# A change to a kernel

A Trainium2 kernel in Tile for eight cores. Each change is traced through the code before it is run; then its result is given, and at the end why.

## The inputs

From the reference program:

~~~python
kernel_name = 'mk_prb_d1_jaxref_r2_24aaca'
_drawn_inputs = setup_float32
def setup_float32(seed: int=0):
    np.random.seed(seed)
    _w = jnp.asarray
    def _L0_attn_setup():
        import jax, jax.numpy as jnp
        import numpy as np
        EMB = 512
        HEADS = 16
        HEAD_DIM = EMB // HEADS
        key = jax.random.key(0)
        ks = jax.random.split(key, 5)
        B, N = (2, 1024)
        x = jax.random.normal(ks[0], (B, N, EMB), dtype=jnp.float32)
        lim_qkv = 1.0 / np.sqrt(EMB)
        qkv_w = jax.random.uniform(ks[1], (3 * EMB, EMB), minval=-lim_qkv, maxval=lim_qkv, dtype=jnp.float32)
        qkv_b = jax.random.uniform(ks[2], (3 * EMB,), minval=-lim_qkv, maxval=lim_qkv, dtype=jnp.float32)
        proj_w = jax.random.uniform(ks[3], (EMB, EMB), minval=-lim_qkv, maxval=lim_qkv, dtype=jnp.float32)
        proj_b = jax.random.uniform(ks[4], (EMB,), minval=-lim_qkv, maxval=lim_qkv, dtype=jnp.float32)
        return {'x': x, 'qkv_w': qkv_w, 'qkv_b': qkv_b, 'proj_w': proj_w, 'proj_b': proj_b}
    _L0_attn_in = _L0_attn_setup()
    def _L0_ffn_setup():
        import jax, jax.numpy as jnp
        import numpy as np
        TOP_K = 2
        key = jax.random.key(0)
        ks = jax.random.split(key, 6)
        B, S, D, E = (8, 2048, 512, 8)
        s = 1.0 / np.sqrt(D)
        return {'x': jax.random.normal(ks[0], (B, S, D), dtype=jnp.float32), 'Wr': jax.random.normal(ks[1], (D, E), dtype=jnp.float32) * s, 'br': jnp.zeros((E,), dtype=jnp.float32), 'W1': jax.random.normal(ks[2], (E, D, D), dtype=jnp.float32) * s, 'b1': jnp.zeros((E, D), dtype=jnp.float32), 'W2': jax.random.normal(ks[3], (E, D, D), dtype=jnp.float32) * s, 'b2': jnp.zeros((E, D), dtype=jnp.float32)}
    _L0_ffn_in = _L0_ffn_setup()
    _d = {'L0_attn_x': _L0_attn_in['x'], 'L0_attn_qkv_w': _L0_attn_in['qkv_w'], 'L0_attn_qkv_b': _L0_attn_in['qkv_b'], 'L0_attn_proj_w': _L0_attn_in['proj_w'], 'L0_attn_proj_b': _L0_attn_in['proj_b'], 'L0_ffn_Wr': _L0_ffn_in['Wr'], 'L0_ffn_br': _L0_ffn_in['br'], 'L0_ffn_W1': _L0_ffn_in['W1'], 'L0_ffn_b1': _L0_ffn_in['b1'], 'L0_ffn_W2': _L0_ffn_in['W2'], 'L0_ffn_b2': _L0_ffn_in['b2']}
    _x0 = _d['L0_attn_x']
    _d['L0_attn_x'] = jax.random.normal(jax.random.fold_in(jax.random.key(0), 1), (4, 2048, 512), dtype=_x0.dtype)
    del _x0
    return _d
def setup_float32(seed=0):
    import zlib
    import numpy as np
    out = dict(_drawn_inputs(seed))
    spreads = {'L0_ffn_br': (0.0, 0.1), 'L0_ffn_b1': (0.0, 0.1), 'L0_ffn_b2': (0.0, 0.1)}
    factors = {'L0_attn_qkv_w': 3.531, 'L0_attn_qkv_b': 4.175, 'L0_attn_proj_b': 3.037}
    for name, (base, spread) in spreads.items():
        noise = np.random.default_rng([zlib.crc32(name.encode()), seed]).standard_normal(out[name].shape)
        drawn = base * np.exp(spread * noise) if base else spread * noise
        out[name] = jnp.asarray(drawn.astype(out[name].dtype))
    for name, factor in factors.items():
        out[name] = (out[name] * factor).astype(out[name].dtype)
    return out
def setup_inputs():
    return {k: jnp.asarray(v).astype(jnp.bfloat16) for k, v in setup_float32(0).items()}
~~~

## The kernel

This version passes the check below.

~~~python
import concourse.bass as bass
import concourse.tile as tile
from contextlib import ExitStack
from concourse import masks, mybir
F32 = mybir.dt.float32
BF16 = mybir.dt.bfloat16
I32 = mybir.dt.int32
U32 = mybir.dt.uint32
AF = mybir.ActivationFunctionType
ALU = mybir.AluOpType
AX = mybir.AxisListType
ACT = mybir.EngineType.Activation
PE = mybir.EngineType.PE
DVE = mybir.EngineType.DVE
PSUM = bass.MemoryType.PSUM
D = 512
OWN = 1024
QC = 256
EPS = 1e-5
SCALE = 32 ** -0.5
GAMMA = 70.0
def input_shard_spec():
    return {"L0_attn_x": (("core_a", "core_b"), None, None)}
def kernel(tc: tile.TileContext, ins: dict, outs: list) -> None:
    nc = tc.nc
    ins = {k: v[tuple(slice(None) for _ in v.shape)] for k, v in ins.items()}
    x = ins["L0_attn_x"]
    qkv_w, qkv_b = ins["L0_attn_qkv_w"], ins["L0_attn_qkv_b"]
    proj_w, proj_b = ins["L0_attn_proj_w"], ins["L0_attn_proj_b"]
    Wr, br = ins["L0_ffn_Wr"], ins["L0_ffn_br"]
    W1, b1 = ins["L0_ffn_W1"], ins["L0_ffn_b1"]
    W2, b2 = ins["L0_ffn_W2"], ins["L0_ffn_b2"]
    out = outs[0][:, :, :].flatten_outer_dims()
    pid = nc.sync.partition_id()
    half = pid % 2
    base_own = nc.sync.snap(half * OWN)
    base_oth = nc.sync.snap(OWN - half * OWN)
    with ExitStack() as st:
        st.enter_context(tc.manual_schedule(engines={PE, ACT, DVE}))
        const = st.enter_context(tc.tile_pool(name="const", bufs=1))
        work = st.enter_context(tc.tile_pool(name="work", bufs=2))
        lnp = st.enter_context(tc.tile_pool(name="lnp", bufs=3))
        pp = st.enter_context(tc.tile_pool(name="pp", bufs=4))
        pap = st.enter_context(tc.tile_pool(name="pap", bufs=4))
        shp = st.enter_context(tc.tile_pool(name="shp", bufs=1))
        qp = st.enter_context(tc.tile_pool(name="qp", bufs=6))
        xt = [const.tile([128, 2, D], BF16, name=f"x{i}") for i in range(4)]
        xt += [shp.tile([128, 2, D], BF16, name=f"x{i}", offset=16 * 1024 + (i - 4) * 2048) for i in range(4, 8)]
        def load_x(eng, i, bases):
            src = x[0, bass.ds(bases[i // 4] + (i % 4) * 256, 256), :]
            eng.dma_start(out=xt[i][:], in_=src.rearrange("(t p) d -> p t d", p=128))
        qw_v = qkv_w.rearrange("(b p) d -> p b d", p=128)
        wraw = shp.tile([128, 12, D], BF16, name="wraw", offset=0)
        praw = shp.tile([128, 4, D], BF16, name="praw", offset=12 * 1024)
        bases = [base_own, base_oth]
        nc.scalar.dma_start(out=wraw[:, 4, :], in_=qw_v[:, 4, :])
        for i in range(8):
            load_x(nc.sync, i, bases)
        epst = const.tile([128, 1], F32, name="epst")
        nc.gpsimd.memset(epst[:], EPS)
        warm = const.tile([128, 1], F32, name="warm")
        nc.scalar.activation(warm[:], epst[:], AF.Sqrt)
        ident = const.tile([128, 128], BF16, name="ident")
        masks.make_identity(nc, ident[:])
        qb = const.tile([128, 12], BF16, name="qb")
        nc.scalar.dma_start(out=qb[:], in_=qkv_b.rearrange("(b p) -> p b", p=128))
        nc.scalar.dma_start(out=wraw[:, 0, :], in_=qw_v[:, 0, :])
        for b in (8, 9):
            nc.scalar.dma_start(out=wraw[:, b, :], in_=qw_v[:, b, :])
        bvb = const.tile([128, D], BF16, name="bvb")
        nc.scalar.dma_start(out=bvb[:], in_=qkv_b[1024:1536].unsqueeze(0).broadcast_to([128, D]))
        x0r = const.tile([1, D], BF16, name="x0r")
        nc.sync.dma_start(out=x0r[:], in_=x[0, 0:1, :])
        x0c = const.tile([128, 4], BF16, name="x0c")
        nc.sync.dma_start(out=x0c[:], in_=x[0, 0, :].rearrange("(k p) -> p k", p=128))
        wr = const.tile([128, 4, 8], BF16, name="wr")
        nc.sync.dma_start(out=wr[:], in_=Wr.rearrange("(k p) e -> p k e", p=128))
        brr = const.tile([1, 8], BF16, name="brr")
        nc.sync.dma_start(out=brr[:], in_=br.unsqueeze(0))
        for g in range(1, 4):
            for part in range(3):
                if part < 2 or g > 1:
                    nc.sync.dma_start(out=wraw[:, part * 4 + g, :], in_=qw_v[:, part * 4 + g, :])
        nc.sync.dma_start(out=praw[:], in_=proj_w.rearrange("(b p) d -> p b d", p=128))
        onesb = const.tile([128, 128], BF16, name="onesb")
        nc.gpsimd.memset(onesb[:], 1.0)
        halves = const.tile([128, 32], BF16, name="halves")
        nc.gpsimd.memset(halves[:], 0.5)
        selr = const.tile([128, 128], BF16, name="selr")
        nc.gpsimd.memset(selr[:], 0.0)
        blk = const.tile([128, 128], BF16, name="blk")
        nc.gpsimd.memset(blk[:], 0.0)
        for j in range(4):
            nc.gpsimd.memset(selr[32 * j:32 * j + 1, :], 1.0)
            nc.gpsimd.memset(blk[32 * j:32 * j + 32, 32 * j:32 * j + 32], 1.0)
        sel3 = const.tile([3, 128], BF16, name="sel3")
        nc.gpsimd.memset(sel3[:], 1.0)
        nc.gpsimd.memset(sel3[0:1, :], 2.0)
        qbf = const.tile([128, 8], F32, name="qbf")
        xnT = [const.tile([128, 4, 256], BF16, name=f"xnT{i}") for i in range(8)]
        xn, mvs, sds = {}, {}, {}
        def ln_stats(i):
            st6 = lnp.tile([128, 2, 6], F32, name="st6")
            mvs[i] = lnp.tile([128, 2, 2], F32, name="mv")
            sds[i] = lnp.tile([128, 2], F32, name="sd")
            for t in range(2):
                nc.vector.bn_stats(st6[:, t, :], xt[i][:, t, :])
                nc.vector.bn_aggr(mvs[i][:, t, :], st6[:, t, :])
        def ln_sqrt(i):
            nc.scalar.activation(sds[i][:], mvs[i][:, :, 1], AF.Sqrt, bias=epst[:])
        def ln_apply(i):
            rs = lnp.tile([128, 2], F32, name="rs")
            nm = lnp.tile([128, 2], F32, name="nm")
            nc.vector.reciprocal(rs[:], sds[i][:])
            nc.vector.scalar_tensor_tensor(nm[:], mvs[i][:, :, 0], -1.0, rs[:], op0=ALU.mult, op1=ALU.mult)
            xn[i] = lnp.tile([128, 2, D], BF16, name="xn")
            nc.gpsimd.tensor_scalar(xn[i][:, 0, :], xt[i][:, 0, :], rs[:, 0:1], nm[:, 0:1], op0=ALU.mult, op1=ALU.add)
            nc.gpsimd.tensor_scalar(xn[i][:, 1, :], xt[i][:, 1, :], rs[:, 1:2], nm[:, 1:2], op0=ALU.mult, op1=ALU.add)
        def transpose_pair(ps, i):
            for t in range(2):
                for k in range(4):
                    nc.tensor.transpose(ps[:, k, t * 128:t * 128 + 128], xn[i][:, t, k * 128:k * 128 + 128], ident[:])
            yield
            nc.scalar.copy(xnT[i][:], ps)
        wT = const.tile([128, 12, 4, 128], BF16, name="wT")
        pT = const.tile([128, 4, D], BF16, name="pT")
        def w_transpose(ps, blks, cp):
            ps = ps.rearrange("p (j k c) -> p j k c", j=2, k=4)
            for j, b in enumerate(blks):
                for k in range(4):
                    nc.tensor.transpose(ps[:, j, k, :], wraw[:, b, k * 128:k * 128 + 128], ident[:])
            yield
            for j, b in enumerate(blks):
                cp(wT[:, b], ps[:, j])
        def p_transpose(ps, k0):
            ps = ps.rearrange("p (k c) -> p k c", k=2)
            for k in range(2):
                for b in range(4):
                    nc.tensor.transpose(ps[:, k, b * 128:b * 128 + 128], praw[:, b, (k0 + k) * 128:(k0 + k) * 128 + 128], ident[:])
            yield
            nc.vector.tensor_copy(pT[:, k0:k0 + 2, :], ps)
        QT, CR, sqq = {}, {}, {}
        KT = [[const.tile([128, 512], BF16, name=f"KT{g}_{i}") for i in range(4)] for g in range(4)]
        V = [[const.tile([128, 2, 256], BF16, name=f"V{g}_{i}") for i in range(8)] for g in range(2)]
        kmx = [const.tile([128, 8], F32, name=f"kmx{g}") for g in range(4)]
        k2 = [const.tile([128, 1], F32, name=f"k2_{g}") for g in range(4)]
        sqk = {}
        def q_proj(ps, c, g):
            for k in range(4):
                nc.tensor.matmul(ps, wT[:, g, k, :], xnT[c][:, k, :], start=k == 0, stop=k == 3)
            yield
            QT[c, g] = qp.tile([128, QC], BF16, name="QT")
            nc.vector.tensor_scalar(QT[c, g][:], ps, qbf[:, g:g + 1], None, op0=ALU.add)
            sqq[c, g] = work.tile([128, QC], BF16, name="sqq")
            nc.gpsimd.tensor_tensor(sqq[c, g][:], QT[c, g][:], QT[c, g][:], op=ALU.mult)
        def q_shift(ps, c, g):
            nc.tensor.matmul(ps, blk[:], sqq[c, g][:], start=True, stop=True)
            yield
            b = work.tile([128, QC], F32, name="qn")
            nc.vector.tensor_scalar(b[:], ps, k2[g][:], None, op0=ALU.mult)
            nc.vector.tensor_scalar(b[:].bitcast(I32), b[:].bitcast(I32), 1, None, op0=ALU.logical_shift_right)
            nc.vector.tensor_scalar(b[:].bitcast(I32), b[:].bitcast(I32), float(0x1FC00100), None, op0=ALU.add)
            CR[c, g] = qp.tile([128, QC], BF16, name="CR")
            nc.vector.tensor_scalar(CR[c, g][:], b[:], -1.01 / SCALE, GAMMA / SCALE, op0=ALU.mult, op1=ALU.add)
        def k_proj(ps, g, i, on_act=False):
            for k in range(4):
                nc.tensor.matmul(ps, wT[:, 4 + g, k, :], xnT[i][:, k, :], start=k == 0, stop=k == 3)
            yield
            dst = KT[g][i // 2][:, (i % 2) * 256:(i % 2) * 256 + 256]
            if on_act:
                nc.scalar.activation(dst, ps, AF.Identity, bias=qbf[:, 4 + g:5 + g])
            else:
                nc.vector.tensor_scalar(dst, ps, qbf[:, 4 + g:5 + g], None, op0=ALU.add)
            if not on_act:
                k_sq(g, i)
        def k_sq(g, i):
            dst = KT[g][i // 2][:, (i % 2) * 256:(i % 2) * 256 + 256]
            sqk[g, i] = work.tile([128, 256], BF16, name="sqk", bufs=4)
            nc.gpsimd.tensor_tensor(sqk[g, i][:], dst, dst, op=ALU.mult)
        def k_norm(ps, g, i):
            nc.tensor.matmul(ps, blk[:], sqk[g, i][:], start=True, stop=True)
            yield
            nc.vector.tensor_reduce(kmx[g][:, i:i + 1], ps, op=ALU.max, axis=AX.X)
            if i == 7:
                k_max(g)
        def k_max(g):
            nc.vector.tensor_reduce(k2[g][:], kmx[g][:], op=ALU.max, axis=AX.X)
            nc.vector.tensor_scalar(k2[g][:], k2[g][:], SCALE * SCALE, None, op0=ALU.mult)
        def v_proj(ps, gp, i, on_act=False):
            ps = ps.rearrange("p (t c) -> p t c", t=2)
            w = wT[:, 8 + 2 * gp:10 + 2 * gp].rearrange("p g k c -> p k g c")
            for t in range(2):
                for k in range(4):
                    nc.tensor.matmul(ps[:, t, :].rearrange("p (g c) -> p g c", g=2), xnT[i][:, k, t * 128:t * 128 + 128], w[:, k],
                                     start=k == 0, stop=k == 3)
            yield
            if on_act:
                nc.scalar.copy(V[gp][i][:], ps)
                nc.gpsimd.tensor_tensor(V[gp][i][:], V[gp][i][:], bvb[:, gp * 256:gp * 256 + 256].unsqueeze(1).broadcast_to([128, 2, 256]),
                                        op=ALU.add)
                return
            nc.vector.tensor_tensor(V[gp][i][:], ps, bvb[:, gp * 256:gp * 256 + 256].unsqueeze(1).broadcast_to([128, 2, 256]),
                                    op=ALU.add)
        def routing(ps):
            st6 = const.tile([1, 6], F32, name="r_st")
            mv = const.tile([1, 2], F32, name="r_mv")
            rs = const.tile([1, 1], F32, name="r_rs")
            nc.vector.bn_stats(st6[:], x0r[:])
            nc.vector.bn_aggr(mv[:], st6[:])
            nc.scalar.activation(rs[:], mv[:, 1:2], AF.Sqrt, bias=epst[0:1, :])
            nc.vector.reciprocal(rs[:], rs[:])
            for k in range(4):
                nc.tensor.matmul(ps[0:1, 0:8], x0c[:, k:k + 1], wr[:, k, :], start=k == 0, stop=k == 3)
            for k in range(4):
                nc.tensor.matmul(ps[0:1, 8:16], onesb[:, 0:1], wr[:, k, :], start=k == 0, stop=k == 3)
            yield
            d = const.tile([1, 16], F32, name="r_d")
            nc.vector.tensor_copy(d[:], ps[0:1, 0:16])
            t1 = const.tile([1, 8], F32, name="r_t1")
            nc.vector.tensor_scalar(t1[:], d[:, 8:16], mv[:, 0:1], None, op0=ALU.mult)
            nc.vector.tensor_tensor(t1[:], d[:, 0:8], t1[:], op=ALU.subtract)
            nc.vector.tensor_scalar(t1[:], t1[:], rs[:], None, op0=ALU.mult)
            sc = const.tile([1, 8], F32, name="r_sc")
            nc.vector.tensor_tensor(sc[:], t1[:], brr[:], op=ALU.add)
            mx = const.tile([1, 8], F32, name="r_mx")
            ix = const.tile([1, 8], U32, name="r_ix")
            nc.vector.max(mx[:], sc[:])
            nc.vector.max_index(ix[:], mx[:], sc[:])
            load_experts(ix)
        w1t = [const.tile([128, 4, D], BF16, name=f"w1_{e}") for e in range(2)]
        w2t = [const.tile([128, 4, D], BF16, name=f"w2_{e}") for e in range(2)]
        b1t = [const.tile([128, 4], BF16, name=f"b1_{e}") for e in range(2)]
        b1f = [const.tile([128, 4], F32, name=f"b1f_{e}") for e in range(2)]
        brow = const.tile([3, D], BF16, name="brow")
        def load_experts(ix):
            nc.sync.dma_start(out=brow[0:1, :], in_=proj_b.unsqueeze(0))
            rr = [nc.sync.value_load(ix[0:1, e:e + 1], min_val=0, max_val=7) for e in range(2)]
            for e in range(2):
                nc.sync.dma_start(out=w1t[e][:], in_=W1[bass.ds(rr[e], 1), :, :].rearrange("o (k p) f -> p (o k) f", p=128))
                nc.sync.dma_start(out=b1t[e][:], in_=b1[bass.ds(rr[e], 1), :].rearrange("o (k p) -> p (o k)", p=128))
            for e in range(2):
                nc.sync.dma_start(out=w2t[e][:], in_=W2[bass.ds(rr[e], 1), :, :].rearrange("o (k p) f -> p (o k) f", p=128))
                nc.sync.dma_start(out=brow[1 + e:2 + e, :], in_=b2[bass.ds(rr[e], 1), :])
        HT = [const.tile([128, 2, 2, 4, 128], BF16, name=f"HT{c}") for c in range(4)]
        def ffn1(ps, e, h2, c):
            ps = ps.rearrange("p (h t q) -> p h t q", h=2, t=2)
            if h2 == 0 and c == 0:
                nc.vector.tensor_copy(b1f[e][:], b1t[e][:])
            for h in range(2):
                hb = 2 * h2 + h
                for k in range(4):
                    nc.tensor.matmul(ps[:, h].rearrange("p t q -> p (t q)"), w1t[e][:, k, hb * 128:hb * 128 + 128], xnT[c][:, k, :],
                                     start=k == 0, stop=k == 3)
            yield
            for h in range(2):
                hb = 2 * h2 + h
                nc.vector.tensor_scalar(HT[c][:, :, e, hb, :], ps[:, h], b1f[e][:, hb:hb + 1], None, op0=ALU.add)
        def gelu(c):
            sl = HT[c][:].rearrange("p a b c d -> p (a b c d)")
            nc.scalar.activation(sl, sl, AF.Gelu)
        def res(c, t):
            return HT[c][:, t].rearrange("p a b c -> p (a b c)").bitcast(F32)
        def ffn2(ps, c, t, part):
            if part == 0:
                nc.tensor.matmul(ps, sel3[:], brow[:], start=True, stop=False)
            for k in range(4):
                nc.tensor.matmul(ps, HT[c][:, t, part, k, :], w2t[part][:, k, :], start=False, stop=part == 1 and k == 3)
            yield
            if part == 1:
                nc.vector.scalar_tensor_tensor(res(c, t), ps, 0.5, xt[c][:, t, :], op0=ALU.mult, op1=ALU.add)
        OT = [const.tile([128, 4, QC], BF16, name=f"OT{c}") for c in range(4)]
        T2 = const.tile([128, QC], F32, name="T2")
        nc.gpsimd.memset(T2[:], 0.0)
        Pt, PA, S = {}, {}, {}
        def qk(n, c, g, i):
            S[n] = [psS.tile([128, 2, 512], F32, name="S") for _ in range(2)]
            for j in range(4):
                sl = slice(32 * j, 32 * j + 32)
                nc.tensor.matmul(S[n][j // 2][:, j % 2, :].rearrange("p (b q) -> p b q", b=2), selr[sl, :],
                                 CR[c, g][sl, :].unsqueeze(1).broadcast_to([32, 2, QC]),
                                 start=True, stop=False, skip_group_check=True)
            for kb in range(2):
                for j in range(4):
                    sl = slice(32 * j, 32 * j + 32)
                    o = (i % 2) * 256 + kb * 128
                    nc.tensor.matmul(S[n][j // 2][:, j % 2, kb * 256:kb * 256 + 256], KT[g][i // 2][sl, o:o + 128],
                                     QT[c, g][sl, :], start=False, stop=True, skip_group_check=True)
        def expo(n):
            Pt[n] = pp.tile([128, 4, 2, QC], BF16, name="P")
            for h in range(2):
                nc.scalar.activation(Pt[n][:, 2 * h:2 * h + 2].rearrange("p j b q -> p j (b q)"), S[n][h][:], AF.Exp, scale=SCALE)
        def padd(n):
            PA[n] = pap.tile([128, 4, QC], BF16, name="PA")
            nc.vector.tensor_tensor(PA[n][:], Pt[n][:, :, 0, :], Pt[n][:, :, 1, :], op=ALU.add)
        def av(n, g, i, acc):
            for kb in range(2):
                for j in range(4):
                    nc.tensor.matmul(acc[32 * j:32 * j + 32, 0:256], V[g // 2][i][:, kb, (g % 2) * 128 + 32 * j:(g % 2) * 128 + 32 * j + 32],
                                     Pt[n][:, j, kb, :], start=i == 0 and kb == 0, stop=i == 7 and kb == 1, skip_group_check=True)
        def sums(n, i, acc):
            for j in range(4):
                nc.tensor.matmul(acc[32 * j:32 * j + 32, 256:512], halves[:], PA[n][:, j, :],
                                 start=False, stop=i == 7, skip_group_check=True)
        def attn_end(c, g, acc, last=False):
            asb = work.tile([128, 2, QC], F32, name="asb")
            rec = work.tile([128, QC], F32, name="rec")
            nc.vector.tensor_scalar(asb[:, 1, :], acc[:, 256:512], 1e-36, None, op0=ALU.max)
            nc.vector.tensor_copy(asb[:, 0, :], acc[:, 0:256])
            for h in range(2):
                sl = slice(h * 128, h * 128 + 128)
                nc.vector.reciprocal(rec[:, sl], asb[:, 1, sl])
                (nc.vector if last else nc.gpsimd).tensor_tensor(OT[c][:, g, sl], asb[:, 0, sl], rec[:, sl], op=ALU.mult)
            nc.gpsimd.tensor_tensor(T2[:], T2[:], rec[:], op=ALU.add)
        mine = {}
        def proj(ps, c, t):
            if t == 0:
                mine[c] = work.tile([128, 2, D], BF16, name="mine")
            for k in range(4):
                nc.tensor.matmul(ps, OT[c][:, k, t * 128:t * 128 + 128], pT[:, k, :], start=k == 0, stop=k == 3)
            yield
            nc.vector.scalar_tensor_tensor(mine[c][:, t, :], ps, 0.5, res(c, t), op0=ALU.mult, op1=ALU.add)
        def emit_out(c):
            ev = shp.tile([128, 8, 2 * D], BF16, name=f"ev{c}", offset=(c % 2) * 16 * 1024)
            with tc.collective(replica_groups=[list(range(8))], shared_outs=[ev[:]], sems=1) as cc:
                (recv,) = cc.sems
                inc = cc.remote_dma_broadcast_einops(ev[:], mine[c][:].rearrange("p t d -> p (t d)"), remote_sem=recv,
                                                     repeat="R p f -> S p R f")
                cc.wait_inc(recv, inc, acquire=[ev[:]])
            for r in range(8):
                dst = out[r * OWN + c * 256:r * OWN + c * 256 + 256, :].rearrange("(t p) d -> p t d", p=128)
                nc.sync.dma_start(out=dst, in_=ev[:, r, :].rearrange("p (t d) -> p t d", t=2))
        NV = 8
        with tc.tile_pool(name="ps0", bufs=1, space=PSUM) as ps0:
            def run(*gens):
                for gen in gens:
                    next(gen)
                for gen in gens:
                    next(gen, None)
            def tl(name, shape=(128, 256), dt=F32, bufs=1):
                return ps0.tile(list(shape), dt, name=name, bufs=bufs)[:]
            run(w_transpose(tl("w", [128, 1024], BF16), [4], nc.scalar.copy))
            for i in range(13):
                if i < 8:
                    ln_stats(i)
                if 1 <= i < 9:
                    ln_apply(i - 1)
                if 4 <= i < 12:
                    k_sq(0, i - 4)
                if 5 <= i:
                    run(k_norm(tl("N", bufs=1), 0, i - 5))
                if 2 <= i < 10:
                    run(transpose_pair(tl("x", [128, 4, 256], BF16, 2), i - 2))
                if 3 <= i < 11:
                    run(k_proj(tl("K", bufs=2), 0, i - 3, on_act=True))
                if i < 8:
                    ln_sqrt(i)
                if i == 1:
                    nc.vector.tensor_copy(qbf[:], qb[:, 0:8])
                    run(w_transpose(tl("w", [128, 1024], BF16), [0, 8], nc.scalar.copy))
                if i == 3:
                    run(q_proj(tl("N", bufs=1), 0, 0))
                if i == 4:
                    run(w_transpose(tl("w", [128, 1024], BF16), [9], nc.scalar.copy))
                if i == 9:
                    rt = routing(tl("R", [1, 512]))
                    next(rt)
                    nc.scalar.activation(warm[:], epst[:], AF.Exp)
                if 5 <= i and i - 5 < NV:
                    run(v_proj(tl("V", [128, 512]), 0, i - 5, on_act=True))
            run(q_shift(tl("N", bufs=1), 0, 0))
            next(rt, None)
        psS = st.enter_context(tc.tile_pool(name="psS", bufs=3, space=PSUM, reuse_waits="tile"))
        psB = st.enter_context(tc.tile_pool(name="psB", bufs=1, space=PSUM, reuse_waits="tile"))
        bank = [psB.tile([128, 512], F32, name=f"bk{i}") for i in range(2)]
        work_q = []
        def add(due, cost, half, fn, *a):
            work_q.append((due, cost, half, fn, a))
        def h_w(bk, blks):
            return w_transpose(bk.bitcast(BF16), blks, nc.vector.tensor_copy)
        def h_p(bk, k0):
            return p_transpose(bk.bitcast(BF16), k0)
        f1 = [(e, h2, c) for e in range(2) for h2 in range(2) for c in range(4)]
        def add_q(c, g):
            add(g * 4 + c, 530, True, q_proj, c, g)
            add(g * 4 + c, 130, True, q_shift, c, g)
        for i in range(NV, 8):
            add(0, 1050, False, v_proj, 0, i)
        for g in range(3):
            add_q(1, g)
            add(4 * g + 2, 530, False, h_w, (4 + g + 1, g + 1))
            add_q(2, g)
            add_q(3, g)
            fill = []
            if g == 0:
                fill += [(260, False, h_w, (10, 11))]
            if g < 2:
                fill += [(1050, False, v_proj, 1, i) for i in range(4 * g, 4 * g + 4)]
            n1 = (5, 6, 5)[g]
            fill += [(1050, False, ffn1) + t for t in f1[:n1]]
            f1 = f1[n1:]
            if g == 2:
                fill += [(530, False, h_p, 0), (530, False, h_p, 2)]
            seq = []
            for i in range(9):
                if i >= 1:
                    seq.append((130, True, k_norm, g + 1, i - 1))
                if i < 8:
                    seq.append((530, True, k_proj, g + 1, i))
            due = 4 * g + 4 if g < 2 else 10
            fill = [(4 * g + 4 if f[2] is not ffn1 else due, *f) for f in fill]
            seq = [(4 * g + 4, *f) for f in seq]
            while seq or fill:
                m = 2 if len(seq) % 2 == 0 else 1
                for w in seq[:m] + fill[:1]:
                    add(*w)
                seq, fill = seq[m:], fill[1:]
            add_q(0, g + 1)
        for c in range(1, 4):
            add_q(c, 3)
        N = 128
        order = [(c, g, i) for g in range(4) for c in range(4) for i in range(8)]
        acc_of = lambda n: bank[(n // 8) % 2]
        qk(0, *order[0])
        credit, CT = 0, 700
        work_q.sort(key=lambda w: w[0])
        issued = {}
        pend = []
        def run_items(n, force=False):
            bk = bank[(n // 8 + (n % 8 > 1)) % 2]
            gens, h, total = [], 0, 0
            while h < 2:
                for w in work_q:
                    due, cost, half, fn, a = w
                    if pend and a != pend[0]:
                        continue
                    if fn in (k_norm, q_shift) and issued.get(a, -9) > n - 2:
                        continue
                    if fn is ffn2 and not pend and n % 8 == 1 and not force:
                        continue
                    break
                else:
                    break
                if h and (half is not True or total + cost > 700):
                    break
                work_q.remove(w)
                if fn is ffn2:
                    pend[:] = [(a[0], a[1], 1)] if a[2] == 0 else []
                if half is None:
                    fn(*a)
                    continue
                gen = fn(bk[:, h * 256:h * 256 + 256] if half else bk[:], *a)
                next(gen)
                gens.append(gen)
                if fn in (k_proj, q_proj):
                    issued[a] = n
                total += cost
                h += 1 if half else 2
            for gen in gens:
                next(gen, None)
            return total
        for n in range(N + 4):
            u, i = n // 8, n % 8
            if n == 80:
                for c in range(4):
                    gelu(c)
                for c in range(4):
                    for t in range(2):
                        for part in range(2):
                            add(12 + c, 1050 + 260 * (part == 0), False, ffn2, c, t, part)
                work_q.sort(key=lambda w: w[0])
            if n < N:
                expo(n)
            if 1 <= n <= N:
                padd(n - 1)
            if n % 2 == 0 and n >= 2:
                for m in (n - 2, n - 1):
                    if m < N:
                        av(m, order[m][1], order[m][2], acc_of(m))
                for m in (n - 3, n - 2):
                    if 0 <= m < N:
                        sums(m, order[m][2], acc_of(m))
                        if order[m][2] == 7:
                            c, g, _ = order[m]
                            attn_end(c, g, acc_of(m), last=m == N - 1)
                            if g == 3 and c < 3:
                                work_q[0:0] = [(0, 1050, False, proj, (c, 0)), (0, 1050, False, proj, (c, 1)), (0, 0, None, emit_out, (c,))]
            if n < N:
                left, pace = 0, 0
                for w in work_q:
                    left += w[1]
                    if w[0] > u:
                        pace = max(pace, left / max(1, (w[0] - u) * 8 - i))
                credit = min(credit + pace, 2500)
                if work_q and i != 2 and (credit > (0 if i % 2 else CT) or work_q[0][0] <= u):
                    credit -= run_items(n)
                if i == 7:
                    while work_q and work_q[0][0] <= u + 1:
                        print("forced", u, work_q[0][3].__name__)
                        issued.clear()
                        credit -= run_items(n, True)
            if n + 1 < N:
                qk(n + 1, *order[n + 1])
        while work_q:
            issued.clear()
            run_items(N - 1, True)
        for t in range(2):
            for _ in proj(bank[t][:], 3, t):
                pass
        emit_out(3)
~~~

## The check

Each version is built for the chip and then run in the instruction-level simulator with its race detector on. The run must end, and the outputs must be finite and agree with the reference within bounds. A version can fail by a data race, a semaphore race, a deadlock, NaN or inf, wrong values, a read of memory that it has not written, or a refusal by the build. The simulator fills memory that was never written with NaN and refuses most reads of bytes that still belong to an earlier tile. Tile gives a tile its slot at its first write; tiles of one tag take their slots in the order in which the code first writes them, while other ready work may be reordered; a deadlock over slots is found when the kernel is built.

## Change 1, to the kernel above

~~~diff
--- before.py
+++ after.py
@@ -35,6 +35,7 @@
     half = pid % 2
     base_own = nc.sync.snap(half * OWN)
     base_oth = nc.sync.snap(OWN - half * OWN)
+    partner = nc.s_assert_within(nc.sync.snap(pid + 1 - half * 2), 0, 7)
     with ExitStack() as st:
         st.enter_context(tc.manual_schedule(engines={PE, ACT, DVE}))
         const = st.enter_context(tc.tile_pool(name="const", bufs=1))
@@ -140,8 +141,9 @@
             yield
             nc.vector.tensor_copy(pT[:, k0:k0 + 2, :], ps)
         QT, CR, sqq = {}, {}, {}
-        KT = [[const.tile([128, 512], BF16, name=f"KT{g}_{i}") for i in range(4)] for g in range(4)]
-        V = [[const.tile([128, 2, 256], BF16, name=f"V{g}_{i}") for i in range(8)] for g in range(2)]
+        KW = 1028
+        KT = [const.tile([128, 2, KW], BF16, name=f"KT{g}") for g in range(4)]
+        V = [const.tile([128, 2, 4, 2, 256], BF16, name=f"V{g}") for g in range(2)]
         kmx = [const.tile([128, 8], F32, name=f"kmx{g}") for g in range(4)]
         k2 = [const.tile([128, 1], F32, name=f"k2_{g}") for g in range(4)]
         sqk = {}
@@ -151,8 +153,8 @@
             yield
             QT[c, g] = qp.tile([128, QC], BF16, name="QT")
             nc.vector.tensor_scalar(QT[c, g][:], ps, qbf[:, g:g + 1], None, op0=ALU.add)
-            sqq[c, g] = work.tile([128, QC], BF16, name="sqq")
-            nc.gpsimd.tensor_tensor(sqq[c, g][:], QT[c, g][:], QT[c, g][:], op=ALU.mult)
+            sqq[c, g] = work.tile([128, QC], BF16, name="sqq", bufs=3)
+            nc.vector.tensor_tensor(sqq[c, g][:], QT[c, g][:], QT[c, g][:], op=ALU.mult)
         def q_shift(ps, c, g):
             nc.tensor.matmul(ps, blk[:], sqq[c, g][:], start=True, stop=True)
             yield
@@ -166,25 +168,42 @@
             for k in range(4):
                 nc.tensor.matmul(ps, wT[:, 4 + g, k, :], xnT[i][:, k, :], start=k == 0, stop=k == 3)
             yield
-            dst = KT[g][i // 2][:, (i % 2) * 256:(i % 2) * 256 + 256]
+            dst = KT[g][:, i // 4, (i % 4) * 256:(i % 4) * 256 + 256]
             if on_act:
                 nc.scalar.activation(dst, ps, AF.Identity, bias=qbf[:, 4 + g:5 + g])
             else:
                 nc.vector.tensor_scalar(dst, ps, qbf[:, 4 + g:5 + g], None, op0=ALU.add)
             if not on_act:
-                k_sq(g, i)
-        def k_sq(g, i):
-            dst = KT[g][i // 2][:, (i % 2) * 256:(i % 2) * 256 + 256]
+                k_sq(g, i, nc.vector)
+        def k_sq(g, i, eng):
+            dst = KT[g][:, i // 4, (i % 4) * 256:(i % 4) * 256 + 256]
             sqk[g, i] = work.tile([128, 256], BF16, name="sqk", bufs=4)
-            nc.gpsimd.tensor_tensor(sqk[g, i][:], dst, dst, op=ALU.mult)
+            eng.tensor_tensor(sqk[g, i][:], dst, dst, op=ALU.mult)
         def k_norm(ps, g, i):
             nc.tensor.matmul(ps, blk[:], sqk[g, i][:], start=True, stop=True)
             yield
             nc.vector.tensor_reduce(kmx[g][:, i:i + 1], ps, op=ALU.max, axis=AX.X)
-            if i == 7:
-                k_max(g)
+            if g == 0 and i == 7:
+                nc.vector.tensor_reduce(k2[g][:], kmx[g][:], op=ALU.max, axis=AX.X)
+                nc.vector.tensor_scalar(k2[g][:], k2[g][:], SCALE * SCALE, None, op0=ALU.mult)
+            if g > 0 and i == 3:
+                nc.vector.tensor_reduce(kf(g, 0), kmx[g][:, 0:4], op=ALU.max, axis=AX.X)
+        def kf(g, h):
+            return KT[g][:, h, 1024:1026].bitcast(F32)
+        def gather(src, name, n):
+            buf = shp.tile([128, 8, n], BF16, name=name, offset=16 * 1024)
+            with tc.collective(replica_groups=[list(range(8))], shared_outs=[buf[:]], sems=1) as cc:
+                (recv,) = cc.sems
+                inc = cc.remote_dma_broadcast_einops(buf[:], src, remote_sem=recv, repeat="R p f -> S p R f")
+                cc.wait_inc(recv, inc, acquire=[buf[:]])
+            return buf[:, bass.ds(partner, 1), :].rearrange("p o f -> p (o f)")
+        def k_share(g):
+            nc.sync.dma_start(out=KT[g][:, 1, :], in_=gather(KT[g][:, 0, :], f"kb{g}", KW))
+        def v_share(r):
+            f = lambda h: V[1][:, h, 2 * r:2 * r + 2].rearrange("p a b c -> p (a b c)")
+            nc.sync.dma_start(out=f(1), in_=gather(f(0), f"vb{r}", 1024))
         def k_max(g):
-            nc.vector.tensor_reduce(k2[g][:], kmx[g][:], op=ALU.max, axis=AX.X)
+            nc.vector.tensor_tensor(k2[g][:], kf(g, 0), kf(g, 1), op=ALU.max)
             nc.vector.tensor_scalar(k2[g][:], k2[g][:], SCALE * SCALE, None, op0=ALU.mult)
         def v_proj(ps, gp, i, on_act=False):
             ps = ps.rearrange("p (t c) -> p t c", t=2)
@@ -195,11 +214,11 @@
                                      start=k == 0, stop=k == 3)
             yield
             if on_act:
-                nc.scalar.copy(V[gp][i][:], ps)
-                nc.gpsimd.tensor_tensor(V[gp][i][:], V[gp][i][:], bvb[:, gp * 256:gp * 256 + 256].unsqueeze(1).broadcast_to([128, 2, 256]),
+                nc.scalar.copy(V[gp][:, i // 4, i % 4], ps)
+                nc.gpsimd.tensor_tensor(V[gp][:, i // 4, i % 4], V[gp][:, i // 4, i % 4], bvb[:, gp * 256:gp * 256 + 256].unsqueeze(1).broadcast_to([128, 2, 256]),
                                         op=ALU.add)
                 return
-            nc.vector.tensor_tensor(V[gp][i][:], ps, bvb[:, gp * 256:gp * 256 + 256].unsqueeze(1).broadcast_to([128, 2, 256]),
+            nc.vector.tensor_tensor(V[gp][:, i // 4, i % 4], ps, bvb[:, gp * 256:gp * 256 + 256].unsqueeze(1).broadcast_to([128, 2, 256]),
                                     op=ALU.add)
         def routing(ps):
             st6 = const.tile([1, 6], F32, name="r_st")
@@ -282,8 +301,8 @@
             for kb in range(2):
                 for j in range(4):
                     sl = slice(32 * j, 32 * j + 32)
-                    o = (i % 2) * 256 + kb * 128
-                    nc.tensor.matmul(S[n][j // 2][:, j % 2, kb * 256:kb * 256 + 256], KT[g][i // 2][sl, o:o + 128],
+                    o = (i % 4) * 256 + kb * 128
+                    nc.tensor.matmul(S[n][j // 2][:, j % 2, kb * 256:kb * 256 + 256], KT[g][sl, i // 4, o:o + 128],
                                      QT[c, g][sl, :], start=False, stop=True, skip_group_check=True)
         def expo(n):
             Pt[n] = pp.tile([128, 4, 2, QC], BF16, name="P")
@@ -295,7 +314,7 @@
         def av(n, g, i, acc):
             for kb in range(2):
                 for j in range(4):
-                    nc.tensor.matmul(acc[32 * j:32 * j + 32, 0:256], V[g // 2][i][:, kb, (g % 2) * 128 + 32 * j:(g % 2) * 128 + 32 * j + 32],
+                    nc.tensor.matmul(acc[32 * j:32 * j + 32, 0:256], V[g // 2][:, i // 4, i % 4, kb, (g % 2) * 128 + 32 * j:(g % 2) * 128 + 32 * j + 32],
                                      Pt[n][:, j, kb, :], start=i == 0 and kb == 0, stop=i == 7 and kb == 1, skip_group_check=True)
         def sums(n, i, acc):
             for j in range(4):
@@ -345,7 +364,7 @@
                 if 1 <= i < 9:
                     ln_apply(i - 1)
                 if 4 <= i < 12:
-                    k_sq(0, i - 4)
+                    k_sq(0, i - 4, nc.gpsimd)
                 if 5 <= i:
                     run(k_norm(tl("N", bufs=1), 0, i - 5))
                 if 2 <= i < 10:
@@ -387,33 +406,26 @@
             add(0, 1050, False, v_proj, 0, i)
         for g in range(3):
             add_q(1, g)
-            add(4 * g + 2, 530, False, h_w, (4 + g + 1, g + 1))
-            add_q(2, g)
-            add_q(3, g)
-            fill = []
+            ks = 4 * g + 2
+            add(ks, 530, False, h_w, (4 + g + 1, g + 1))
+            fill = [(1050, False, ffn1) + t for t in f1[:8]]
+            f1 = f1[8:]
             if g == 0:
-                fill += [(260, False, h_w, (10, 11))]
-            if g < 2:
-                fill += [(1050, False, v_proj, 1, i) for i in range(4 * g, 4 * g + 4)]
-            n1 = (5, 6, 5)[g]
-            fill += [(1050, False, ffn1) + t for t in f1[:n1]]
-            f1 = f1[n1:]
+                fill[0:0] = [(260, False, h_w, (10, 11))] + [(1050, False, v_proj, 1, i) for i in range(4)]
             if g == 2:
                 fill += [(530, False, h_p, 0), (530, False, h_p, 2)]
-            seq = []
-            for i in range(9):
-                if i >= 1:
-                    seq.append((130, True, k_norm, g + 1, i - 1))
-                if i < 8:
-                    seq.append((530, True, k_proj, g + 1, i))
-            due = 4 * g + 4 if g < 2 else 10
-            fill = [(4 * g + 4 if f[2] is not ffn1 else due, *f) for f in fill]
-            seq = [(4 * g + 4, *f) for f in seq]
-            while seq or fill:
-                m = 2 if len(seq) % 2 == 0 else 1
-                for w in seq[:m] + fill[:1]:
-                    add(*w)
-                seq, fill = seq[m:], fill[1:]
+            for i in range(4):
+                add(ks, 530, True, k_proj, g + 1, i)
+            add_q(2, g)
+            for i in range(4):
+                add(ks, 130, True, k_norm, g + 1, i)
+            add(ks, 0, None, k_share, g + 1)
+            add_q(3, g)
+            for j, w in enumerate(fill):
+                add(4 * g + 4, *w)
+                if g == 0 and j in (2, 4):
+                    add(4 * g + 4, 0, None, v_share, j // 2 - 1)
+            add(4 * g + 4, 0, None, k_max, g + 1)
             add_q(0, g + 1)
         for c in range(1, 4):
             add_q(c, 3)
@@ -423,44 +435,57 @@
         qk(0, *order[0])
         credit, CT = 0, 700
         work_q.sort(key=lambda w: w[0])
-        issued = {}
-        pend = []
+        issued, pend = {}, []
+        def ready(n, w, force):
+            due, cost, half, fn, a = w
+            if pend:
+                return fn is ffn2 and a == pend[0]
+            if fn is ffn2:
+                return a[2] == 0 and (force or n % 8 != 1)
+            if fn is k_norm:
+                return (k_proj, a) in issued and (force or issued[k_proj, a] < n)
+            if fn is q_shift:
+                return (q_proj, a) in issued and (a[1] == 0 or (k_max, (a[1],)) in issued) and (force or issued[q_proj, a] < n)
+            if fn is q_proj:
+                return sum(f is q_proj and (q_shift, b) not in issued for f, b in issued) < 2
+            if fn is k_share:
+                return all((k_norm, (a[0], i)) in issued for i in range(4))
+            if fn is v_share:
+                return all((v_proj, (1, 2 * a[0] + i)) in issued for i in range(2))
+            if fn is k_max:
+                return (k_share, a) in issued and (force or issued[k_share, a] < n - 9)
+            return True
         def run_items(n, force=False):
             bk = bank[(n // 8 + (n % 8 > 1)) % 2]
-            gens, h, total = [], 0, 0
+            gens, h, total, now = [], 0, 0, []
             while h < 2:
-                for w in work_q:
-                    due, cost, half, fn, a = w
-                    if pend and a != pend[0]:
-                        continue
-                    if fn in (k_norm, q_shift) and issued.get(a, -9) > n - 2:
-                        continue
-                    if fn is ffn2 and not pend and n % 8 == 1 and not force:
-                        continue
+                w = next((w for w in work_q if ready(n, w, force)), None)
+                if w is None:
                     break
-                else:
-                    break
-                if h and (half is not True or total + cost > 700):
+                due, cost, half, fn, a = w
+                if h and (half is not True or total + cost > 1100):
                     break
                 work_q.remove(w)
+                if half is None:
+                    fn(*a)
+                    issued[fn, a] = n
+                    continue
                 if fn is ffn2:
                     pend[:] = [(a[0], a[1], 1)] if a[2] == 0 else []
-                if half is None:
-                    fn(*a)
-                    continue
                 gen = fn(bk[:, h * 256:h * 256 + 256] if half else bk[:], *a)
                 next(gen)
                 gens.append(gen)
-                if fn in (k_proj, q_proj):
-                    issued[a] = n
+                now.append((fn, a))
                 total += cost
                 h += 1 if half else 2
             for gen in gens:
                 next(gen, None)
+            for f in now:
+                issued[f] = n
             return total
         for n in range(N + 4):
             u, i = n // 8, n % 8
-            if n == 80:
+            if n == 64:
                 for c in range(4):
                     gelu(c)
                 for c in range(4):
@@ -496,12 +521,10 @@
                 if i == 7:
                     while work_q and work_q[0][0] <= u + 1:
                         print("forced", u, work_q[0][3].__name__)
-                        issued.clear()
                         credit -= run_items(n, True)
             if n + 1 < N:
                 qk(n + 1, *order[n + 1])
         while work_q:
-            issued.clear()
             run_items(N - 1, True)
         for t in range(2):
             for _ in proj(bank[t][:], 3, t):
~~~

### Trace

1. The diff in order.
- `partner` is a new sync register value.
- `KT` becomes four tiles `[128, 2, 1028]` and `V` two tiles `[128, 2, 4, 2, 256]`.
- `sqq` gets 3 buffers, and its square moves to VectorE.
- `k_sq` takes an engine.
- `k_norm` ends differently for g 0 and g above 0. `kf` is a float32 view of columns 1024:1026.
- `gather`, `k_share` and `v_share` are new: buffers in `shp` at offset 16 KiB, one semaphore per collective, and a DMA on sync.
- `k_max` combines two halves.
- `v_proj`, `qk` and `av` are re-indexed.
- The work list is rebuilt: 4 k_proj per g, 8 ffn1 per g.
- `ready` replaces the inline tests, and the packing limit goes from 700 to 1100.
- `gelu` moves from n = 80 to n = 64.

2. Partner and token order. pid 0 gives 0+1-0 = 1, pid 1 gives 1+1-2 = 0, pid 7 gives 6. Cores 2b and 2b+1 load the same batch with `base_own` 0 and 1024. The partner's half 0 is therefore this core's half 1. K block i%4 of half 1 and V block i%4 of half 1 are the same partner tokens. `v_share(r)` moves blocks 2r and 2r+1, so r = 0, 1 cover all four. The values line up.

3. Indices. i = 0: `KT[g][sl, 0, 0:128]`. i = 5, kb = 1: half 1, o = 256+128 = 384. i = 7: o reaches 896:1024. V at i = 7 is `[:, 1, 3]`. All are in bounds and match the writes `i // 4, (i % 4) * 256`. For g = 0 the prologue writes both halves itself.

4. Space. `KT` goes from 16 × 1024 = 16384 to 4 × 4128 = 16512 bytes (each tile's 4112 bytes padded to a multiple of 32) and V is unchanged. `sqq` adds 512. `kb` ends at 16384 + 8·1028·2 = 32832, 64 past the old end of `shp`. Growth is about 700 bytes. The total:
- const about 121,200
- work 15,872
- lnp 6,720
- pp 16,384
- pap 8,192
- shp 32,832
- qp 6,144

That is about 207,300 of about 212,800. It fits, with about 5.4 KiB left.

5. Can qk read half 1 before it is emitted? `qk(32)` is emitted at the end of n = 31. Before it, the loop at i = 7 forces every item with due ≤ 4: k_share (due 2), v_share, k_max and q(0,1) (due 4). The same happens at n = 63 and 95. The writers come first in emission, and Tile adds the semaphores.

6. Can the forced loop spin? The first ready item is taken. k_norm needs its k_proj from an earlier call, k_share needs four k_norm, and k_max under force needs only k_share. At most two q_proj can be waiting on q_shift, and these wait only on k_max. k_proj and ffn1 are always ready. Some item is always ready, so the loop ends.

7. Slots. `sqk` has 4 buffers and four k_proj precede four k_norm; the next group's k_proj follows those in due order. `sqq` has 3 for at most two unshifted q. `qp` has 6: the two-q limit and the due order keep q close to the running unit, and q(0,1) and q(1,1) are the most that wait on `k_max`. No slot cycle shows.

8. PSUM. Two k_proj, 530+530 = 1060, now share a bank in halves. The second `start=True` clears has_written bits over the bank, but the first group has already issued all four matmuls, and TensorE completes matmuls in program order. The PSUM page of the Trainium skill says bits are cleared and data kept. No partial sum is lost. ffn2 part 0 at i = 7 uses bank (u+1)%2 and part 1 at i = 0 of the next unit the same one; i = 1 is excluded for part 0 and i = 2 is skipped. The pair stays on one bank.

9. gelu at n = 64. The 16 ffn1 are split as 8 due 4 and 8 due 8; all are forced by n = 63. `HT` is complete. ffn2 is due 12+c, ahead of proj(c), which is inserted at n = 8(12+c)+10. h_p is due 12.

10. The new collective buffers. kb1, vb0, vb1, kb2, kb3, ev1 and ev3 share offset 16 KiB, first over x4..x7. Those were last read by the prologue's `tensor_scalar` on GpSimd. Each gather names `shared_outs=[buf[:]]` and `acquire=[buf[:]]`, as `emit_out` does for its reused slots. How ready signals reach the peers is inside the builder and not printed; the order of collectives is the same on every core. The DMA after it reads `buf` on sync, which holds `partner`, so the register is local.

11. New operands. `kf` is 4-byte aligned: half 0 at 2048, half 1 at 2056+2048 = 4104. `k_max` reads two `[128,1]` SBUF inputs both starting at partition 0, so VectorE has no quadrant mismatch. Only `kmx[g][:, 0:4]` is read for g above 0, and four k_norm write it. `sqq` on VectorE reads the same tile twice, which is legal.

12. Who writes every byte that `k_share` sends? The source is `KT[g][:, 0, :]`, columns 0 to 1027. k_proj for i = 0..3 writes 0:1024. `kf(g, 0)` writes 1024:1026. Does anything write 1026:1028? `KT` has no memset, the tiles lie in `const` with one buffer each, and no other line names those columns. They are still unwritten when `remote_dma_broadcast_einops(buf[:], src, ...)` reads them, for g = 1, 2 and 3 on every core.

13. What follows from that. Four bytes per partition of never-written memory, two NaN bf16, are read by the broadcast, land in `kb`, and are read again by `nc.sync.dma_start(out=KT[g][:, 1, :], ...)` into columns 1026:1028 of half 1. No compute reads them: qk stops at 1024 and kf at 1026. The outputs would be unaffected, so the question is only whether the read itself is refused. The check names a read of unwritten memory as a failure, and this read occurs on every schedule. `v_share` has no such gap: its 1024 elements are all written by two v_proj.

14. Weighing. Scheduling, slots, banks and values all close. The one certain irregularity is the padding of `KW = 1028`, read at the first `k_share(1)`. If a plain copy of unwritten bytes is let through, the version should pass, because the pad is never consumed. If it is checked, the stop comes at the first broadcast of `KT[1]`, as an unwritten read rather than a bad output. The forecast is that failure, with real doubt over how strictly a copy is checked.

Verdict before the run: it reads memory that it has not written, or goes out of bounds (chance of passing: 42 in 100).

### Result

The version read memory that it had not written, or went out of bounds.

~~~text
concourse.bass_interp.WorkerFailure: Worker process crashed during simulation: 6 (exit code 1)
Worker 6 raised RuntimeError: Attempt to read data for sbuf tensor KT1_225 (id: 42) accessed memory that's partially uninitialized
~~~

## Why change 1 failed

Another version passed the same check. Against the failing version:

~~~diff
--- before.py
+++ after.py
@@ -141,7 +141,7 @@
             yield
             nc.vector.tensor_copy(pT[:, k0:k0 + 2, :], ps)
         QT, CR, sqq = {}, {}, {}
-        KW = 1028
+        KW = 1026
         KT = [const.tile([128, 2, KW], BF16, name=f"KT{g}") for g in range(4)]
         V = [const.tile([128, 2, 4, 2, 256], BF16, name=f"V{g}") for g in range(2)]
         kmx = [const.tile([128, 8], F32, name=f"kmx{g}") for g in range(4)]
@@ -516,7 +516,7 @@
                     if w[0] > u:
                         pace = max(pace, left / max(1, (w[0] - u) * 8 - i))
                 credit = min(credit + pace, 2500)
-                if work_q and i != 2 and (credit > (0 if i % 2 else CT) or work_q[0][0] <= u):
+                if work_q and i != 2 and (credit > (0 if i % 2 else CT) or work_q[0][0] <= u or (pend and i == 1)):
                     credit -= run_items(n)
                 if i == 7:
                     while work_q and work_q[0][0] <= u + 1:
~~~

The rule comes from the message and from the check's stated terms: here the broadcast's read of its source may not cover SBUF bytes that were never written.

`KW = 1028` gives each half of `KT[g]` 1028 columns. For g = 1, `k_proj` with i = 0 to 3 writes 0:1024 of half 0, and the `tensor_reduce` into `kf(g, 0)` writes 1024:1026. Nothing writes 1026:1028 of half 0, which is four bytes in each partition. `k_share(1)` passes the whole `KT[g][:, 0, :]` as the source of `remote_dma_broadcast_einops`. That is the first such read, and the message names `KT1_225` as "partially uninitialized". The instruction is not named, but the broadcast is the only read of `KT[1]` in the code that covers the gap; the DMA after it reads `kb1`.

In the kernel before change 1 no K tile was sent. `qk` read only the 128 columns it multiplied, all of them written by `k_proj`.

`KW = 1026` removes the two columns, so every byte sent has a writer. This cures the gap and does not hide it. `kf` stays 4-byte aligned, at bytes 2048 and 2052 + 2048 = 4100.

On a chip the two stray columns would only be copied to the partner's columns 1026:1028 of half 1. `qk` stops at 1024 and `kf` at 1026, so by the code only the checker objects.

The trace in hindsight. The forecast was right, and for the right cause. Step 12 decided it by asking who writes every byte that `k_share` sends.

Step 8 is false where it says "The pair stays on one bank." Part 0 may be issued at i = 0 on `bank[u % 2]`. If `credit` is then at most 0 at i = 1 and nothing is due, part 1 skips i = 1 and i = 2. At i = 3 it takes `bank[(u + 1) % 2]`, the other bank. Whether the credits ever reach that case was not run; the same gate stands in the kernel before change 1. The second hunk of the passing version, `(pend and i == 1)`, closes it by issuing part 1 at i = 1; it has no bearing on the unwritten read.

The result settles the doubt in steps 13 and 14 for this broadcast: its read, which only copies the unwritten bytes, is refused too. The space total in step 4 recounts correctly.

Step 1 says "8 ffn1 per g"; that holds for g = 0 and 1 only, since `f1` is empty at g = 2, as the split in step 9 implies. Steps 6 and 7 put the limit on unshifted q at two, but for a `q_proj` `issued` is updated only at the end of a call. With one q already waiting, the test lets two `q_proj` into one call, which makes three. The three buffers of `sqq` still hold them.

To carry over. When a change sends or copies a whole padded tile where earlier code read only slices, list the writer of every column, padding included. Bytes that no compute consumes still count as read by this checker.
